# A change to a kernel

A Trainium2 kernel in raw Bass for eight cores. Each change is traced through the code before it is run; then its result is given, and at the end why.

## The inputs

From the reference program:

~~~python
kernel_name = 'mk_sandwich_d1_jaxref_1024_f1374e'
def setup_inputs(seed: int = 0):
    np.random.seed(seed)
    _w = jnp.asarray
    def _L0_attn_setup():
        import math
        import jax, jax.numpy as jnp
        import numpy as np
        D_MODEL = 1024
        N_HEADS = 16
        D_K = D_MODEL // N_HEADS
        EPS = 1e-06
        def _kernel_feats(data, P):
            norm = 1.0 / math.sqrt(math.sqrt(D_K))
            proj = jnp.einsum('bhnd,fd->bhnf', data * norm, P)
            return jax.nn.relu(proj) + 1e-06
        key = jax.random.key(seed)
        ks = jax.random.split(key, 10)
        B, N = (4, 8192)
        s = 1.0 / math.sqrt(D_MODEL)
        inp = {'x': jax.random.normal(ks[0], (B, N, D_MODEL), jnp.float32), 'Wq': jax.random.normal(ks[1], (D_MODEL, D_MODEL), jnp.float32) * s, 'bq': jnp.zeros((D_MODEL,), jnp.float32), 'Wk': jax.random.normal(ks[2], (D_MODEL, D_MODEL), jnp.float32) * s, 'bk': jnp.zeros((D_MODEL,), jnp.float32), 'Wv': jax.random.normal(ks[3], (D_MODEL, D_MODEL), jnp.float32) * s, 'bv': jnp.zeros((D_MODEL,), jnp.float32), 'Wo': jax.random.normal(ks[4], (D_MODEL, D_MODEL), jnp.float32) * s, 'bo': jnp.zeros((D_MODEL,), jnp.float32), 'P': jax.random.normal(ks[5], (D_K, D_K), jnp.float32)}
        return inp
    _L0_attn_in = _L0_attn_setup()
    def _L0_ffn_setup():
        import jax, jax.numpy as jnp
        import numpy as np
        MANT_BITS = 8
        _PWL_X = jnp.linspace(-4.0, 4.0, 33, dtype=jnp.float32)
        _PWL_Y = 0.5 * _PWL_X * (1.0 + jax.lax.erf(_PWL_X / jnp.sqrt(jnp.float32(2.0))))
        def float2fix(x, mantissa_bits):
            s = jnp.float32(2.0 ** mantissa_bits)
            q = jnp.round(x * s) / s
            return x + jax.lax.stop_gradient(q - x)
        def pwlin_gelu_basic(x, mantissa_bits_in, mantissa_bits_out):
            xq = float2fix(x, mantissa_bits_in)
            y = jnp.interp(xq, _PWL_X, _PWL_Y)
            y = jnp.where(xq > 4.0, xq, jnp.where(xq < -4.0, jnp.float32(0.0), y))
            return float2fix(y, mantissa_bits_out)
        key = jax.random.key(seed)
        k_x, k_w1, k_b1, k_w2, k_b2 = jax.random.split(key, 5)
        dim, ff_dim = (1024, 4096)
        B, S = (32, 512)
        sc1 = 1.0 / np.sqrt(dim)
        sc2 = 1.0 / np.sqrt(ff_dim)
        return {'x': jax.random.normal(k_x, (B, S, dim), dtype=jnp.float32), 'w1': jax.random.uniform(k_w1, (dim, ff_dim), jnp.float32, -sc1, sc1), 'b1': jax.random.uniform(k_b1, (ff_dim,), jnp.float32, -sc1, sc1), 'w2': jax.random.uniform(k_w2, (ff_dim, dim), jnp.float32, -sc2, sc2), 'b2': jax.random.uniform(k_b2, (dim,), jnp.float32, -sc2, sc2)}
    _L0_ffn_in = _L0_ffn_setup()
    _d = {
        "L0_attn_x": _L0_attn_in["x"],
        "L0_attn_Wq": _L0_attn_in["Wq"],
        "L0_attn_bq": _L0_attn_in["bq"],
        "L0_attn_Wk": _L0_attn_in["Wk"],
        "L0_attn_bk": _L0_attn_in["bk"],
        "L0_attn_Wv": _L0_attn_in["Wv"],
        "L0_attn_bv": _L0_attn_in["bv"],
        "L0_attn_Wo": _L0_attn_in["Wo"],
        "L0_attn_bo": _L0_attn_in["bo"],
        "L0_attn_P": _L0_attn_in["P"],
        "L0_ffn_w1": _L0_ffn_in["w1"],
        "L0_ffn_b1": _L0_ffn_in["b1"],
        "L0_ffn_w2": _L0_ffn_in["w2"],
        "L0_ffn_b2": _L0_ffn_in["b2"],
    }
    _x0 = _d["L0_attn_x"]
    _d["L0_attn_x"] = jax.random.normal(jax.random.fold_in(jax.random.key(seed), 1), (32, 2048, 1024), dtype=_x0.dtype)
    del _x0
    return _d
~~~

## The kernel

This version passes the check below. Parts that the changes do not touch are left out, as marked.

~~~python
import contextlib
import numpy as np
import ml_dtypes
import concourse.bass as bass
import concourse.mybir as mybir
from concourse.bass_utils import run_bass_kernel_spmd
F32 = mybir.dt.float32
BF16 = mybir.dt.bfloat16
I32 = mybir.dt.int32
AF = mybir.ActivationFunctionType
ALU = mybir.AluOpType
BFNP = ml_dtypes.bfloat16
AX = mybir.AxisListType.X
B, N, D, H, DK, FF = 32, 2048, 1024, 16, 64, 4096
NCORES = 8
BCORE = B // NCORES
NT = BCORE * N // 128
NBLK = NT // 2
# ... lines 19 to 24 stand in the diff
MAGIC = 49152.0
def build_program():
    nc = bass.Bass("TRN2", target_bir_lowering=False)
    def inp(name, shape, dt=F32):
        return nc.dram_tensor(name, shape, dt, kind="ExternalInput").ap()
    xin = inp("xin", [BCORE, N, D])
# ... lines 31 to 34 left out
    w1_d = inp("w1_d", [D, FF])
    w2_d = inp("w2_d", [FF, D])
# ... lines 37 to 42 left out
    b2_d = inp("b2_d", [1, D])
# ... lines 44 to 48 left out
    w2scr = nc.dram_tensor("w2scr", [128, 32 * D], BF16).ap()
    w1scr = nc.dram_tensor("w1scr", [128, 4 * FF], BF16).ap()
# ... lines 51 to 53 left out
    with es:
        sems = {}
        def sem(name):
            if name not in sems:
                sems[name] = es.enter_context(nc.semaphore("s_" + name))
            return sems[name]
        base = 16512
        KB = 1024
        def sb(name, kb, cols, dt):
            off = base + int(kb * KB)
            return nc.alloc_sbuf_tensor_at(name, [128, cols], dt, offset=off, align_bytes=32)[:]
# ... lines 65 to 68 left out
        w1 = sb("w1", 0, 8 * FF, BF16)
# ... lines 70 to 78 left out
        xr = [sb(f"xr{i}", k, D, F32) for i, k in enumerate((128, 132, 136, 140, 156, 160))]
        xn = [sb(f"xn{i}", 144 + 2 * i, D, BF16) for i in range(2)]
        xnT = [sb(f"xnT{i}", k, D, BF16).rearrange("p (c j) -> p c j", j=128)
               for i, k in enumerate((158, 152, 154, *range(0, 28, 2), 172.25, 148, 150, 156))]
# ... lines 83 to 94 stand in the diff
        ksbc = sb("ksbc", 198.5, D, BF16)
        mst = [sb(f"mst{i}", 200.5 + 2 * i, D, BF16) for i in range(2)]
# ... lines 97 to 103 left out
        qc = sb("qc", 207.375, 16, F32)
        den = [sb(f"den{i}", 207.4375 + i / 16, 16, F32) for i in range(2)]
# ... lines 106 to 115 stand in the diff
        qf = [sb(f"qf{i}", k, 8 * 256, BF16).rearrange("p (c j) -> p c j", j=256)
              for i, k in enumerate((164, 174.25))]
        xnF = [sb(f"xnF{i}", k, 8 * 256, BF16).rearrange("p (c j) -> p c j", j=256)
               for i, k in enumerate((178.25, 186.25))]
        xn2 = sb("xn2", 144, D, BF16)
# ... lines 121 to 127 stand in the diff
        rsA = sb("rsA", 206.5, NT, F32)
        st = sb("st", 206.75, 96, F32)
# ... lines 130 to 134 left out
        bk = [es.enter_context(nc.psum_tensor(f"bk{i}", [128, 512], F32)) for i in range(8)]
        bk = [b[:] for b in bk]
# ... lines 137 to 148 left out
        def m_evicted(s, c, hf):
            if s == BCORE - 1:
# ... lines 151 to 157 stand in the diff
        @block.tensor
        def _(pe):
            def transpose_x(t):
                pe.wait_ge(sem("xn"), t + 1)
# ... lines 162 to 192 left out
            def k_proj(t):
                for hf in range(2):
# ... lines 195 to 202 left out
                    if t >= 18:
                        pe.wait_ge(sem("qe"), 2 * (t - 18) + hf + 1)
# ... lines 205 to 213 left out
            def v_proj(t):
                for hf in range(2):
# ... lines 216 to 222 left out
                    elif s >= 0 and u == 1:
                        pe.wait_ge(sem("kso"), 2 * s + hf + 1)
# ... lines 225 to 233 left out
            def q_proj(r):
                if r == 0:
                    pe.wait_ge(sem("foldQ"), 16)
                for hf in range(2):
# ... lines 238 to 242 left out
                    i.then_inc(sem("qmm"), 1)
            def kv_acc(t):
# ... lines 245 to 250 left out
                if u == 0 and s:
                    pe.wait_ge(sem("kve"), 3 * s)
# ... lines 253 to 258 left out
                i.then_inc(sem("kvmm"), 1)
            def ksum_bc(s, t):
                if s < BCORE - 1:
# ... lines 262 to 271 stand in the diff
                    pe.wait_ge(sem("te"), 8)
                for c in range(8):
                    i = pe.transpose(psT[:, c * 128:c * 128 + 128], in_=kvb[:, c, :], identity=idb)
                i.then_inc(sem("kvtmm"), 1)
            def m_mm(s, c, t):
                for hf in range(2):
# ... lines 278 to 281 left out
                    if s < BCORE - 1:
# ... lines 283 to 290 stand in the diff
            def o_proj(J, s2):
                for hf in range(2):
                    if hf == 0 and s2 == 0:
                        pe.wait_ge(sem(f"f{J % 2}"), 16 * (J // 2 + 1))
                        if J % 8 == 0:
                            for k in range(4):
                                pe.wait_ge(sem(f"msb{k}"), 16 * (J // 8 + 1))
                    pe.wait_ge(sem("oseed"), 4 * J + 2 * s2 + hf + 1)
                    for c in range(8):
                        i = pe.matmul(FB[hf], lhsT=qf[J % 2][:, c, s2 * 128:s2 * 128 + 128],
                                      rhs=msb[:, c * D + hf * 512:c * D + hf * 512 + 512],
                                      start=False, stop=(c == 7), skip_group_check=True)
                    i.then_inc(sem("omm"), 1)
            def w1_mm(g, a):
                j, i = divmod(g, NQ)
                if i == 0 and a == 0:
                    pe.wait_ge(sem("t0"), 464 + 16 * j)
                    pe.wait_ge(sem("t1"), 464 + 16 * j)
                    if j == 0:
# ... lines 310 to 316 stand in the diff
                    fc = 4 * i + 2 * a + sub
                    for d in range(8):
                        ins = pe.matmul(HB[a][:, sub * 256:sub * 256 + 256],
                                        lhsT=w1[:, d * FF + fc * 128:d * FF + fc * 128 + 128],
# ... lines 321 to 323 left out
            def w2_mm(q):
                j, i = divmod(q, NQ)
                for n in range(4):
# ... lines 327 to 331 left out
                    for f in range(4):
                        pr = 2 * q + f // 2
                        if n == 0 and f % 2 == 0:
                            pe.wait_ge(sem(f"w{pr % 6}"), 16 * (pr // 6 + 1))
# ... lines 336 to 355 left out
            for t in range(1, NT + 17):
# ... lines 357 to 373 left out
                if (u == 1 and 0 <= s < BCORE - 1) or t == NT:
                    ksum_bc(s, t)
                if s >= 0 and u == 4:
# ... lines 377 to 391 stand in the diff
                    o_proj(J, 0)
                if g >= LAG:
                    w2_mm(g - LAG)
                if front and i == 4:
                    o_proj(J, 1)
        @block.vector
        def _(v):
            def cast_w(k, dst, src, landed):
                a = slice(2 * k * D, (2 * k + 1) * D)
                v.tensor_copy(out=dst[:, a], in_=src[:, a])._wait_ge(sem(landed), 16).then_inc(sem("castV"), 1)
# ... lines 402 to 408 left out
            def apply(t):
# ... lines 410 to 414 left out
                v.tensor_scalar(out=xn[t % 2], in0=xr[t % 4], scalar1=mv[:, 2 * t:2 * t + 1],
                                scalar2=rsA[:, t:t + 1], op0=ALU.subtract, op1=ALU.mult)._wait_ge(
                    sem("rs"), t + 1).then_inc(sem("xn"), 1)
# ... lines 418 to 420 left out
            def fold_out(n, dst):
                hf, d = divmod(n % 16, 8)
                v.tensor_copy(out=dst[:, d * D + hf * 512:d * D + hf * 512 + 512], in_=bk[n % 4])._wait_ge(
                    sem("foldmm"), n + 1).then_inc(sem("foldV"), 1)
            def k_add(t, hf):
                if t >= 2 and hf == 0:
                    v.wait_ge(sem("kvmm"), t - 1)
# ... lines 428 to 435 left out
            def ksum_diag(s):
                if s:
                    v.wait_ge(sem("kvtmm"), s)
                v.tensor_tensor(out=kvb, in0=idb.unsqueeze(1).to_broadcast([128, 8, 128]),
                                in1=kvs[:, :, 128:129].to_broadcast([128, 8, 128]), op=ALU.mult)._wait_ge(
                    sem("kve"), 3 * s + 3).then_inc(sem("dg"), 1)
            def ksum_out(s):
# ... lines 443 to 467 stand in the diff
                    v.wait_ge(sem("qc"), 2 * (r // 16) + 2)
                v.tensor_tensor(out=d, in0=d, in1=qc, op=ALU.add)._wait_ge(
                    sem("dsum"), r + 1).then_inc(sem("dadd"), 1)
                v.reciprocal(out=i, in_=d)._wait_ge(sem("dadd"), r + 1).then_inc(sem("drec"), 1)
# ... lines 472 to 479 stand in the diff
                if s == 0:
                    v.wait_ge(sem("c1"), 32)
                    v.wait_ge(sem("c4"), 16)
                v.wait_ge(sem("ksmm"), 2 * s + 2)
                for c in range(8):
                    i = v.scalar_tensor_tensor(out=kvb[:, c, :], in0=bvb[:, c * 128:c * 128 + 128],
                                               scalar=kvs[:, c, 128:129], in1=kvs[:, c, 0:128],
                                               op0=ALU.mult, op1=ALU.add)
                i.then_inc(sem("kvb"), 1)
                v.tensor_tensor(out=kvb, in0=kvb, in1=mskb.unsqueeze(1).to_broadcast([128, 8, 128]),
                                op=ALU.mult)._wait_ge(sem("kvb"), s + 1).then_inc(sem("mk"), 1)
            def kv_t_out(s):
                if s:
                    v.wait_ge(sem("mmm"), 16 * s)
                v.tensor_copy(out=kvT, in_=psT)._wait_ge(sem("kvtmm"), s + 1).then_inc(sem("kvT"), 1)
            def m_out(s, c):
# ... lines 496 to 498 left out
                v.tensor_copy(out=mst[c % 2][:, 512:1024], in_=bk[3])._wait_ge(
                    sem("mmm"), 2 * n + 2).then_inc(sem("me_v"), 1)
            def centre_wo(c):
# ... lines 502 to 504 left out
                v.reduce_sum(out=m, in_=a, axis=AX).then_inc(sem("cw"), 1)
                v.tensor_scalar(out=m, in0=m, scalar1=-1.0 / D, scalar2=None, op0=ALU.mult)._wait_ge(
# ... lines 507 to 509 left out
            def centre_bo():
                m = col(90)
                v.reduce_sum(out=m, in_=bot, axis=AX)._wait_ge(sem("bo"), 16).then_inc(sem("cb"), 1)
                v.tensor_scalar(out=m, in0=m, scalar1=-1.0 / D, scalar2=None, op0=ALU.mult)._wait_ge(
# ... lines 514 to 516 left out
            def x2_add(J, s2):
                m = 2 * J + s2
                v.wait_ge(sem(f"x{m % 6}"), x_landed(m))
                for hf in range(2):
                    a = xr[m % 6][:, hf * 512:hf * 512 + 512]
                    v.scalar_tensor_tensor(out=a, in0=FB[hf], scalar=col(50 + 5 * s2), in1=a,
                                           op0=ALU.mult, op1=ALU.add)._wait_ge(
                        sem("or"), 3 * m + 3).then_inc(sem("xres"), 1)
            def x2_norm(J, s2):
                m = 2 * J + s2
                v.wait_ge(sem(f"t{1 - s2}" if m else "t0"), 464 + 16 * ((m - 1) // 2))
                v.tensor_scalar(out=xn2, in0=xr[m % 6], scalar1=mv[:, 2 * m:2 * m + 1],
                                scalar2=col(60 + 5 * s2), op0=ALU.subtract, op1=ALU.mult)._wait_ge(
                    sem("r2"), 4 * m + 4).then_inc(sem("xa"), 1)
# ... lines 531 to 559 left out
            def y_add(j, s2):
                m = 2 * j + s2
                v.tensor_tensor(out=rr[s2], in0=rr[s2], in1=xr[m % 6], op=ALU.add)._wait_ge(
                    sem("nrm"), m + 1).then_inc(sem("add"), 1)
            v.memset(one, 1.0).then_inc(sem("vinit"), 1)
# ... lines 565 to 569 left out
            v.tensor_scalar(out=pbf, in0=pbf, scalar1=CNORM, scalar2=None,
                            op0=ALU.mult).then_inc(sem("pbf"), 1)
            v.tensor_copy(out=bkx.rearrange("p (c j) -> p c j", c=8),
                          in_=bkn.unsqueeze(2).to_broadcast([128, 8, 128])).then_inc(sem("bkx"), 1)
            v.tensor_copy(out=bqx.rearrange("p (c j) -> p c j", c=8),
                          in_=bqn.unsqueeze(2).to_broadcast([128, 8, 128])).then_inc(sem("bqx"), 1)
# ... lines 576 to 605 left out
            apply(2)
# ... lines 607 to 633 stand in the diff
                    v.tensor_scalar(out=b1s, in0=b1s, scalar1=256.0, scalar2=None,
                                    op0=ALU.mult).then_inc(sem("b1s"), 1)
# ... lines 636 to 641 left out
                if 0 <= s < BCORE - 1 and 5 <= u < 13:
# ... lines 643 to 658 stand in the diff
                front = J < NBLK
                q = g - LAG
                if front and i == 4:
                    x2_add(J, 0)
                if 1 <= g <= NG:
                    gelu_d(g - 1)
                    gelu_p(g - 1)
                if front and i == 5:
                    x2_norm(J, 0)
                    x2_add(J, 1)
                if front and i == 6:
                    x2_norm(J, 1)
                if j and i in (5, 6):
                    y_add(j - 1, i - 5)
# ... lines 673 to 678 stand in the diff
                    for n in range(4):
# ... lines 680 to 683 left out
        def _(a):
            def cast_w(k, dst, src, landed):
                b = slice((2 * k + 1) * D, (2 * k + 2) * D)
                a.copy(out=dst[:, b], in_=src[:, b])._wait_ge(sem(landed), 16).then_inc(sem("castS"), 1)
            def fold_k_out(n):
                hf, d = divmod(n, 8)
                a.copy(out=wkp[:, d * D + hf * 512:d * D + hf * 512 + 512], in_=bk[n % 4])._wait_ge(
                    sem("foldmm"), n + 1).then_inc(sem("foldS"), 1)
            def fold_q_out(n):
                hf, d = divmod(n, 8)
                a.copy(out=wqp[:, d * D + hf * 512:d * D + hf * 512 + 512], in_=bk[n % 2])._wait_ge(
                    sem("foldqmm"), n + 1).then_inc(sem("foldQ"), 1)
            def v_out(t):
                for hf in range(2):
                    if t >= 2 and hf == 0:
                        a.wait_ge(sem("kvmm"), t - 1)
                    a.copy(out=vt[t % 2][:, hf * 4:hf * 4 + 4, 0:128], in_=chunks(bk[2 + hf]))._wait_ge(
                        sem("vmm"), 2 * t + hf + 1).then_inc(sem("ve"), 1)
            def q_seed(r):
                t = r + 17
# ... lines 704 to 720 stand in the diff
                    a.wait_ge(sem("mk"), s)
                for i, n in enumerate((3, 3, 2)):
                    a.copy(out=kvs[:, 3 * i:3 * i + n, :],
                           in_=bk[5 + i][:, 0:129 * n].rearrange("p (c j) -> p c j", j=129))._wait_ge(
                        sem("kvmm"), 16 * s + 16).then_inc(sem("kve"), 1)
            def m_out(s, c):
# ... lines 727 to 730 left out
                for hf in range(2 if last else 1):
                    a.copy(out=mst[c % 2][:, hf * 512:hf * 512 + 512], in_=bk[(4 if last else 2) + hf])._wait_ge(
                        sem("mmm"), 2 * n + hf + 1).then_inc(sem("me_s"), 1)
            def o_seed(J, s2):
                for hf in range(2):
                    if J == 0 and s2 == 0:
                        a.wait_ge(sem("ve"), 2 * NT)
                        a.wait_ge(sem("cb"), 3)
                    elif s2 == 0:
                        a.wait_ge(sem("xres"), 4 * J - 1 + hf)
                    else:
                        a.wait_ge(sem("xres"), 4 * J + hf + 1)
                    a.copy(out=FB[hf], in_=bot[:, hf * 512:hf * 512 + 512]).then_inc(sem("oseed"), 1)
            def acc_seed(j, n):
                hf = n % 2
                if j == 0:
                    if n == 0:
                        a.wait_ge(sem("b2"), 16)
                        a.wait_ge(sem("me_s"), 40)
                        a.wait_ge(sem("qe"), 2 * NT)
                else:
                    a.wait_ge(sem("dr"), 4 * (j - 1) + n + 1)
                a.copy(out=ACC[n], in_=b2t[:, hf * 512:hf * 512 + 512]).then_inc(sem("aseed"), 1)
            def o_square(J, s2):
# ... lines 755 to 770 left out
            def x2_square(J, s2):
                m = 2 * J + s2
                if s2 or J < 2:
                    a.wait_ge(sem("sq"), m + 1)
                else:
                    a.wait_ge(sem("sq3"), 2 * J - 2)
                if m >= 2:
                    a.wait_ge(sem("r2"), 4 * (m - 2) + 4)
                a.wait_ge(sem("xres"), 2 * m + 2)
                a.activation(out=junk, in_=xr[m % 6], func=AF.Square,
                             accum_out=col(56 + 5 * s2)).then_inc(sem("sq2"), 1)
# ... lines 782 to 794 left out
            def y_norm(j, s2):
                m = 2 * j + s2
                o = 28 + 9 * s2
                a.activation(out=rr[s2], in_=rr[s2], func=AF.Identity, scale=col(o + 7),
                             bias=col(o + 8))._wait_ge(sem("fr"), 7 * m + 7).then_inc(sem("nrm"), 1)
            def gelu_k(g, h):
                i = g % NQ
# ... lines 802 to 807 stand in the diff
                for sub in range(2):
                    fc = 4 * i + 2 * h + sub
                    o = h * 512 + sub * 256
                    ins = a.activation(out=kbuf[g % 2][:, o:o + 256], in_=HB[h][:, sub * 256:sub * 256 + 256],
                                       func=AF.Identity, scale=256.0, bias=b1s[:, fc:fc + 1])
                    if sub == 0:
                        ins._wait_ge(sem("w1mm"), 2 * g + h + 1)
# ... lines 815 to 821 stand in the diff
                             bias=c_seg)._wait_ge(sem("kk"), 2 * g + 2).then_inc(sem("seg"), 1)
            def gelu_y01(g):
                if g >= 2:
                    a.wait_ge(sem("z"), g - 1)
                a.activation(out=y0b[g % 2], in_=segb, func=AF.Gelu, scale=0.25)._wait_ge(
# ... lines 827 to 832 left out
            for hf in range(2):
                a.copy(out=bqb[:, hf * 512:hf * 512 + 512], in_=bk[hf])._wait_ge(
# ... lines 835 to 841 left out
                fold_k_out(n)
# ... lines 843 to 857 stand in the diff
                    fold_q_out(2 * (t - 6))
# ... lines 859 to 888 stand in the diff
                if g < NG:
# ... lines 890 to 892 left out
                if front and i == 5:
                    o_square(J, 1)
# ... lines 895 to 916 left out
        def _(p):
            def rstd(t):
                ve = col(24 + t % 4)
                p.tensor_scalar(out=ve, in0=mv[:, 2 * t + 1:2 * t + 2], scalar1=1.0, scalar2=EPS_LN,
                                op0=ALU.mult, op1=ALU.add)._wait_ge(sem("mv"), t + 1).then_inc(sem("ve1"), 1)
                p.tensor_tensor(out=rsA[:, t:t + 1], in0=ve, in1=c_half, op=ALU.pow)._wait_ge(
                    sem("ve1"), t + 1).then_inc(sem("rs"), 1)
            def o_rstd(J, s2):
                m = 2 * J + s2
                o = 46 + 5 * s2
                if m >= 2:
                    p.wait_ge(sem("xres"), 2 * (m - 2) + 2)
                p.tensor_tensor(out=col(o + 2), in0=col(o), in1=col(o + 1), op=ALU.add)._wait_ge(
                    sem("sq"), m + 1).then_inc(sem("or"), 1)
                p.tensor_scalar(out=col(o + 3), in0=col(o + 2), scalar1=1.0 / D, scalar2=EPS_LN, op0=ALU.mult,
                                op1=ALU.add)._wait_ge(sem("or"), 3 * m + 1).then_inc(sem("or"), 1)
                p.tensor_tensor(out=col(o + 4), in0=col(o + 3), in1=c_half, op=ALU.pow)._wait_ge(
                    sem("or"), 3 * m + 2).then_inc(sem("or"), 1)
            def x2_rstd(J, s2):
                m = 2 * J + s2
                o = 56 + 5 * s2
                mean = mv[:, 2 * m:2 * m + 1]
                if m >= 2:
                    p.wait_ge(sem("xa"), m - 1)
                p.tensor_tensor(out=col(o + 1), in0=mean, in1=mean, op=ALU.mult).then_inc(sem("r2"), 1)
                p.tensor_scalar(out=col(o + 2), in0=col(o), scalar1=1.0 / D, scalar2=EPS_LN, op0=ALU.mult,
                                op1=ALU.add)._wait_ge(sem("sq2"), m + 1).then_inc(sem("r2"), 1)
                p.tensor_tensor(out=col(o + 3), in0=col(o + 2), in1=col(o + 1), op=ALU.subtract)._wait_ge(
                    sem("r2"), 4 * m + 2).then_inc(sem("r2"), 1)
                p.tensor_tensor(out=col(o + 4), in0=col(o + 3), in1=c_half, op=ALU.pow)._wait_ge(
                    sem("r2"), 4 * m + 3).then_inc(sem("r2"), 1)
            def y_rstd(j, s2):
# ... lines 949 to 956 left out
                p.tensor_tensor(out=col(o + 5), in0=col(o + 4), in1=col(o + 4), op=ALU.mult)._wait_ge(
                    sem("fr"), 7 * m + 2).then_inc(sem("fr"), 1)
                p.tensor_scalar(out=col(o + 6), in0=col(o + 2), scalar1=1.0 / D, scalar2=EPS_LN, op0=ALU.mult,
# ... lines 960 to 962 left out
                p.tensor_tensor(out=col(o + 7), in0=col(o + 6), in1=c_half, op=ALU.pow)._wait_ge(
# ... lines 964 to 969 stand in the diff
            p.wait_ge(sem("castV"), 8)
# ... lines 971 to 974 left out
            for t in range(1, NT):
                if t + 4 < NT:
                    rstd(t + 4)
# ... lines 978 to 997 stand in the diff
                front = J < NBLK
                if j and i in (3, 4):
                    y_rstd(j - 1, i - 3)
                if front and i == 5:
                    o_rstd(J, 1)
# ... lines 1003 to 1009 left out
        def _(y):
# ... lines 1011 to 1013 left out
            def load_x(t):
                if t >= 4:
                    y.wait_ge(sem("xn"), t - 3)
                y.dma_start(out=xr[t % 4], in_=xtile[t]).then_inc(sem(f"x{t % 4}"), 16)
            def transpose_x(t):
                if t >= 21:
                    y.wait_ge(sem("qmm"), 2 * (t - 21) + 2)
                y.wait_ge(sem("xn"), t + 1)
                y.dma_start_transpose(out=xnT[t % 21], in_=xn[t % 2]).then_inc(x_turned(t)[0], 16)
# ... lines 1023 to 1029 stand in the diff
                y.dma_start(out=mscr[s, :, c * D:c * D + D], in_=mst[c % 2]).then_inc(sem(f"m{c % 2}"), 16)
            def load_q(J):
                if J >= 2:
                    y.wait_ge(sem("omm"), 4 * (J - 2) + 4)
# ... lines 1034 to 1047 stand in the diff
            def load_m(s, k):
                a = slice(2 * k * D, 2 * k * D + 2 * D)
# ... lines 1050 to 1056 left out
            def load_w2(n):
                o = (n % 16) * 2 * D
                if n == 0:
# ... lines 1060 to 1066 stand in the diff
                    y.wait_ge(sem("w2mm"), w2_read((n - 6) // 2))
                y.dma_start(out=w2r[n % 6], in_=w2scr[:, o:o + 2 * D]).then_inc(sem(f"w{n % 6}"), 16)
            def y_store(j, s2):
                m = 2 * j + s2
                y.wait_ge(sem("add"), m + 1)
                y.dma_start(out=ytile[m], in_=rr[s2]).then_inc(sem(f"o{s2}"), 16)
# ... lines 1073 to 1088 left out
            for t in range(1, NT + 18):
                s, u = divmod(t, 16)
                s -= 1
                if t == 3:
                    y.dma_start(out=bvb, in_=bvb_d).then_inc(sem("c4"), 16)
                    y.wait_ge(sem("castV"), 8)
                    y.wait_ge(sem("castS"), 8)
                if t in (3, 4, 6, 8):
                    k = (3, 4, 6, 8).index(t)
# ... lines 1098 to 1100 left out
                                in_=rows(wo_t)[:, 2 * k:2 * k + 2, :]).then_inc(sem(f"wo{k}"), 16)
                if t + 7 < NT:
# ... lines 1103 to 1147 stand in the diff
                front = J < NBLK
                q = g - LAG
                if front and i == 7 and J + 1 < NBLK:
                    load_x2(2 * J + 2)
                    load_x2(2 * J + 3)
# ... lines 1153 to 1209 left out
~~~

## The check

Each version is built for the chip and then run in the instruction-level simulator with its race detector on. The run must end, and the outputs must be finite and agree with the reference within bounds. A version can fail by a data race, a semaphore race, a deadlock, NaN or inf, wrong values, a read of memory that it has not written, or a refusal by the build. The simulator fills memory that was never written with NaN and refuses most reads of bytes that still belong to an earlier tile. The race detector takes semaphore waits and drains, with what follows from them, as order. Queue order serves between TensorE's matmuls and transposes, except in the row-tile case below; on another engine it does not order a compute instruction's write after an earlier compute instruction's read, whatever the distance. It also counts as data races, when nothing orders them, two engines on one PSUM bank and 32-partition quadrant, reads included; two matmuls from different row tiles of one tiling mode into one bank and quadrant; and two Pool instructions in which different Q7 cores both read or both write the same 16 partitions, the cores being counted from each operand's start partition. A wait on an engine's compute instruction covers its earlier compute instructions. Most reads of SBUF or PSUM bytes last written under another tensor's name are refused, padding included.

## Change 1, to the kernel above

~~~diff
--- before.py
+++ after.py
@@ -19,6 +19,7 @@
 NQ = 8
 LAG = 3
 NG = NBLK * NQ
+TAIL = NT - 16
 CNORM = float(DK ** -0.25)
 EPS_LN = 1e-5
 EPS_ATT = 1e-6
@@ -83,12 +84,12 @@
         kf = [sb(f"kf{i}", 160 + 2 * i, D, BF16) for i in range(2)]
         vt = [sb(f"vt{i}", 164 + 2080 * i / KB, 8 * 130, BF16).rearrange("p (c j) -> p c j", j=130)
               for i in range(2)]
-        qr = [sb(f"qr{i}", 168.25 + 2 * i, D, BF16) for i in range(2)]
-        prod = [sb(f"prod{i}", k, D, F32) for i, k in enumerate((28, 186.25))]
-        qn = [sb(f"qn{i}", 174.25 + 2 * i, D, BF16) for i in range(2)]
+        qr = [sb(f"qr{i}", k, D, BF16) for i, k in enumerate((168.25, 170.25, 136, 138))]
+        prod = [sb(f"prod{i}", k, D, F32) for i, k in enumerate((28, 160, 190.25))]
+        qn = [sb(f"qn{i}", k, D, BF16) for i, k in enumerate((174.25, 176.25, 140, 142))]
         bkb = sb("bkb", 178.25, D, F32)
-        bqb = sb("bqb", 182.25, D, F32)
-        bvb = sb("bvb", 186.25, D, F32)
+        bvb = sb("bvb", 182.25, D, F32)
+        bqb = sb("bqb", 186.25, D, F32)
         kvs = sb("kvs", 190.25, 8 * 129, F32).rearrange("p (c j) -> p c j", j=129)
         kvb = sb("kvb", 194.5, D, BF16).rearrange("p (c j) -> p c j", j=128)
         kvT = sb("kvT", 196.5, D, BF16)
@@ -106,10 +107,10 @@
         rden = [sb(f"rden{i}", 207.5625 + i / 16, 16, F32) for i in range(2)]
         msb = sb("msb", 64, 8 * D, BF16)
         w2r = [sb(f"w2r{i}", k, 2 * D, BF16) for i, k in enumerate((80, 84, 88, 92, 190.25, 194.5))]
-        y0b = [sb(f"y0b{i}", 96 + 4 * i, D, F32) for i in range(2)]
-        y1b = sb("y1b", 104, D, F32)
-        rr = [sb(f"rr{i}", 112 + 4 * i, D, F32) for i in range(2)]
-        kbuf = [sb(f"kbuf{i}", 120 + 4 * i, D, I32) for i in range(2)]
+        rr = [sb(f"rr{i}", 96 + 4 * i, D, F32) for i in range(2)]
+        y0b = [sb(f"y0b{i}", 112 + 4 * i, D, F32) for i in range(2)]
+        y1b = sb("y1b", 120, D, F32)
+        kbuf = [sb(f"kbuf{i}", k, D, I32) for i, k in enumerate((124, 200.5))]
         jbi = sb("jbi", 148, D, I32)
         jbf = jbi.bitcast(F32)
         segb = sb("segb", 168.25, D, I32)
@@ -121,7 +122,7 @@
         junk = sb("junk", 146, D, BF16)
         yb = [sb(f"yb{i}", k, D, BF16) for i, k in enumerate((172.25, 182.25, 184.25))]
         bot = sb("bot", 152, D, F32)
-        b2t = sb("b2t", 108, D, F32)
+        b2t = sb("b2t", 104, D, F32)
         idb = sb("idb", 204.5, 128, BF16)
         one = sb("one", 204.75, 128, BF16)
         mv = sb("mv", 206, 2 * NT, F32)
@@ -151,7 +152,17 @@
                 return sem("me_s"), 24 + 2 * c + hf + 1
             return sem("me_v" if hf else "me_s"), 8 * s + c + 1
         def q_banks(r):
-            return (6, 7) if r >= NT - 15 and r % 2 else (0, 1)
+            if r < TAIL or r % 2:
+                return (0, 1)
+            return (6, 7) if r < NT - 2 else (4, 5)
+        def q_feat(r):
+            return qr[r % 2 + (2 if r >= TAIL else 0)]
+        def q_scaled(r):
+            return qn[r % 2 + (2 if r >= TAIL else 0)]
+        def q_prod(r):
+            if r >= TAIL and r % 2 == 0:
+                return prod[1]
+            return prod[2 if r >= NT - 7 else 0]
         def x_turned(t):
             return sem(f"t{t % 2}"), 16 * ((t - 8) // 2 + 1)
         block = es.enter_context(nc.Block())
@@ -262,10 +273,12 @@
                     pe.wait_ge(sem("ve"), 2 * t + 2)
                 pe.wait_ge(sem("dg"), s + 1)
                 for hf in range(2):
-                    pe.matmul(bk[(2 if s < BCORE - 1 else 6) + hf], lhsT=one,
+                    pe.matmul(bk[(2 if s < BCORE - 1 else 4) + hf], lhsT=one,
                               rhs=kvb[:, 4 * hf:4 * hf + 4, :], start=True, stop=True).then_inc(sem("ksmm"), 1)
             def kv_transpose(s):
                 pe.wait_ge(sem("mk"), s + 1)
+                if s == BCORE - 1:
+                    pe.wait_ge(sem("kso"), 2 * BCORE)
                 if s:
                     pe.wait_ge(sem("kvT"), s)
                 else:
@@ -283,8 +296,6 @@
                         pe.wait_ge(sem("ve"), 2 * t + hf + 1)
                     elif c:
                         pe.wait_ge(*m_evicted(s, c - 1, hf))
-                    elif hf:
-                        pe.wait_ge(sem("kve"), 3 * s + 1)
                     i = pe.matmul(bk[(2 if s < BCORE - 1 else 4) + hf], lhsT=kvT[:, c * 128:c * 128 + 128],
                                   rhs=wo[:, c * D + hf * 512:c * D + hf * 512 + 512], start=True, stop=True)
                     i.then_inc(sem("mmm"), 1)
@@ -310,7 +321,7 @@
                         pe.wait_ge(sem("gw1"), 256)
                         pe.wait_ge(sem("w1l"), 64)
                 if g == 0:
-                    pe.wait_ge(sem("qe"), 2 * NT - 1 + a)
+                    pe.wait_ge(sem("qe"), 2 * (NT - 4) + a + 1)
                 else:
                     pe.wait_ge(sem("kk"), 2 * (g - 1) + a + 1)
                 for sub in range(2):
@@ -377,15 +388,18 @@
                     kv_transpose(s)
                 if s >= 0 and 5 <= u < 13:
                     m_mm(s, u - 5, t)
+                if t == NT + 5:
+                    o_proj(0, 0)
                 if t == NT + 8:
-                    o_proj(0, 0)
-                if t == NT + 11:
                     o_proj(0, 1)
+                if t >= NT + 14:
+                    w1_mm(t - NT - 14, 0)
+                    w1_mm(t - NT - 14, 1)
             for g in range(NG + LAG):
                 j, i = divmod(g, NQ)
                 J = j + 1
                 front = J < NBLK
-                if g < NG:
+                if LAG <= g < NG:
                     w1_mm(g, 0)
                     w1_mm(g, 1)
                 if front and i == 3:
@@ -443,25 +457,29 @@
                 if s:
                     v.wait_ge(sem("prod"), 16 * s)
                     v.wait_ge(sem("dsum"), 16 * s)
+                for hf in range(2):
+                    v.tensor_copy(out=ksbc[:, hf * 512:hf * 512 + 512],
+                                  in_=bk[(2 if s < BCORE - 1 else 4) + hf])._wait_ge(
+                        sem("ksmm"), 2 * s + hf + 1).then_inc(sem("kso"), 1)
+            def ksum_eps(s):
+                if s:
                     v.wait_ge(sem("dadd"), 16 * s)
-                for hf in range(2):
-                    v.tensor_copy(out=ksbc[:, hf * 512:hf * 512 + 512],
-                                  in_=bk[(2 if s < BCORE - 1 else 6) + hf])._wait_ge(
-                        sem("ksmm"), 2 * s + hf + 1).then_inc(sem("kso"), 1)
                 v.reduce_sum(out=qc, in_=ksbc.rearrange("p (h j) -> p h j", h=16), axis=AX)._wait_ge(
                     sem("kso"), 2 * s + 2).then_inc(sem("qc"), 1)
                 v.tensor_scalar(out=qc, in0=qc, scalar1=EPS_ATT, scalar2=EPS_ATT, op0=ALU.mult,
                                 op1=ALU.add)._wait_ge(sem("qc"), 2 * s + 1).then_inc(sem("qc"), 1)
             def q_den(r):
-                if r:
-                    v.wait_ge(sem("dsum"), r)
-                if r % 16 == 0:
-                    v.wait_ge(sem("kso"), 2 * (r // 16) + 2)
-                pr = prod[r >= NT - 14]
-                v.tensor_tensor(out=pr, in0=qr[r % 2], in1=ksbc, op=ALU.mult)._wait_ge(
-                    sem("qe"), 2 * r + 2).then_inc(sem("prod"), 1)
-                v.reduce_sum(out=den[r % 2], in_=pr.rearrange("p (h j) -> p h j", h=16),
-                             axis=AX)._wait_ge(sem("prod"), r + 1).then_inc(sem("dsum"), 1)
+                if r < TAIL:
+                    if r:
+                        v.wait_ge(sem("dsum"), r)
+                    if r % 16 == 0:
+                        v.wait_ge(sem("kso"), 2 * (r // 16) + 2)
+                    v.tensor_tensor(out=q_prod(r), in0=q_feat(r), in1=ksbc, op=ALU.mult)._wait_ge(
+                        sem("qe"), 2 * r + 2).then_inc(sem("prod"), 1)
+                if r >= 2:
+                    v.wait_ge(sem("drec"), r - 1)
+                v.reduce_sum(out=den[r % 2], in_=q_prod(r).rearrange("p (h j) -> p h j", h=16), axis=AX)._wait_ge(
+                    *((sem("prod"), r + 1) if r < TAIL else (sem("prodP"), r - TAIL + 1))).then_inc(sem("dsum"), 1)
             def q_norm(r):
                 d, i = den[r % 2], rden[r % 2]
                 if r % 16 == 0:
@@ -472,8 +490,8 @@
                 if r >= 2:
                     v.wait_ge(sem(f"q{r % 2}"), 16 * (r // 2))
                 heads = "p (h j) -> p h j"
-                v.scalar_tensor_tensor(out=qn[r % 2].rearrange(heads, h=16),
-                                       in0=qr[r % 2].rearrange(heads, h=16), scalar=EPS_ATT,
+                v.scalar_tensor_tensor(out=q_scaled(r).rearrange(heads, h=16),
+                                       in0=q_feat(r).rearrange(heads, h=16), scalar=EPS_ATT,
                                        in1=i.unsqueeze(2).to_broadcast([128, 16, 64]), op0=ALU.add,
                                        op1=ALU.mult)._wait_ge(sem("drec"), r + 1).then_inc(sem("qn"), 1)
             def kv_mask(s):
@@ -607,27 +625,44 @@
             apply(3)
             evac(2)
             stats(4)
-            for t in range(1, NT + 18):
+            for t in range(1, NT + 16):
                 s, u = divmod(t, 16)
                 s -= 1
                 if u == 2 and 0 <= s < BCORE - 1:
                     ksum_out(s)
+                    ksum_eps(s)
+                if t == NT + 2:
+                    kv_mask(s)
+                if t == NT + 4:
+                    kv_t_out(s)
+                if t == NT + 7:
+                    x2_add(0, 0)
+                if t == NT + 8:
+                    x2_norm(0, 0)
+                if t == NT + 10:
+                    x2_add(0, 1)
+                if t == NT + 11:
+                    x2_norm(0, 1)
                 if t >= 18:
                     q_den(t - 18)
+                if t == NT:
+                    ksum_diag(s)
+                if t == NT + 1:
+                    ksum_out(s)
                 if 1 < t < NT:
                     k_add(t, 0)
                 if t >= 18:
                     q_norm(t - 18)
+                if t == NT + 1:
+                    ksum_eps(s)
                 if 1 < t < NT:
                     k_add(t, 1)
                     k_floor(t)
-                if (u == 1 and 0 <= s < BCORE - 1) or t == NT:
+                if u == 1 and 0 <= s < BCORE - 1:
                     ksum_diag(s)
-                if t == NT + 1:
-                    ksum_out(s)
-                if s >= 0 and u == 3:
+                if 0 <= s < BCORE - 1 and u == 3:
                     kv_mask(s)
-                if s >= 0 and u == 4:
+                if 0 <= s < BCORE - 1 and u == 4:
                     kv_t_out(s)
                 if t == 3:
                     v.wait_ge(sem("c1"), 32)
@@ -643,16 +678,8 @@
                     m_out(s, u - 5)
                 if 4 <= t < 12:
                     centre_wo(t - 4)
-                if t == NT + 4:
+                if t == NT - 1:
                     centre_bo()
-                if t == NT + 10:
-                    x2_add(0, 0)
-                if t == NT + 12:
-                    x2_norm(0, 0)
-                if t == NT + 13:
-                    x2_add(0, 1)
-                if t == NT + 15:
-                    x2_norm(0, 1)
             for g in range(NG + LAG):
                 j, i = divmod(g, NQ)
                 J = j + 1
@@ -673,6 +700,9 @@
                 if 1 <= g <= NG:
                     gelu_z(g - 1)
                     gelu_y(g - 1)
+                if 1 <= g <= 2:
+                    q_den(NT - 3 + g)
+                    q_norm(NT - 3 + g)
                 if g < NG:
                     gelu_j(g)
                 if g >= LAG and q % NQ == NQ - 1:
@@ -704,17 +734,25 @@
                 for hf in range(2):
                     if t < NT:
                         a.wait_ge(sem("ka"), 2 * t + hf + 1)
-                    elif r == NT - 15:
-                        a.wait_ge(sem("kso"), 2 * BCORE - 1 + hf)
+                    elif r == TAIL - 1:
+                        a.wait_ge(sem("qe"), 2 * (r - 1) + hf + 1)
+                    elif r == TAIL:
+                        a.wait_ge(sem("kve"), 3 * BCORE)
+                    elif r == NT - 2:
+                        a.wait_ge(sem("me_s"), 40)
                     else:
-                        a.wait_ge(sem("qe"), 2 * (r - 2 if r >= NT - 13 else NT - 16 if r == NT - 14 else r - 1) + hf + 1)
+                        a.wait_ge(sem("qe"), 2 * (r - 2) + hf + 1)
                     a.copy(out=bk[q_banks(r)[hf]],
                            in_=bqb[:, hf * 512:hf * 512 + 512]).then_inc(sem("qseed"), 1)
             def q_out(r):
                 for hf in range(2):
+                    if r == TAIL:
+                        a.wait_ge(sem("xn"), NT)
                     if r >= 2 and hf == 0:
                         a.wait_ge(sem("qn"), r - 1)
-                    a.activation(out=qr[r % 2][:, hf * 512:hf * 512 + 512], in_=bk[q_banks(r)[hf]],
+                        if r - 2 >= TAIL:
+                            a.wait_ge(sem("prodP"), r - 2 - TAIL + 1)
+                    a.activation(out=q_feat(r)[:, hf * 512:hf * 512 + 512], in_=bk[q_banks(r)[hf]],
                                  func=AF.Relu)._wait_ge(sem("qmm"), 2 * r + hf + 1).then_inc(sem("qe"), 1)
             def kv_out(s):
                 if s:
@@ -802,6 +840,9 @@
                 if h == 0:
                     if g == 0:
                         a.wait_ge(sem("b1s"), 1)
+                    if g == 1:
+                        a.wait_ge(sem("m0"), 256)
+                        a.wait_ge(sem("m1"), 256)
                     if g >= 2:
                         a.wait_ge(sem("j"), g - 1)
                         a.wait_ge(sem("seg"), g - 1)
@@ -815,7 +856,7 @@
                 ins.then_inc(sem("kk"), 1)
             def gelu_seg(g):
                 if g == 0:
-                    a.wait_ge(sem("qn"), NT)
+                    a.wait_ge(sem("qn"), TAIL)
                 else:
                     a.wait_ge(sem("y1"), g)
                 a.activation(out=segb, in_=kbuf[g % 2], func=AF.Identity, scale=1.0 / 64.0,
@@ -843,15 +884,13 @@
             for k in range(4):
                 cast_w(k, wv, wvf, f"lv{k}")
             v_out(0)
-            for t in range(1, NT + 17):
+            for t in range(1, NT + 15):
                 s, u = divmod(t, 16)
                 s -= 1
                 if t == 17:
                     a.wait_ge(sem("bqe"), 2)
-                if 17 <= t <= NT + 2:
+                if 17 <= t <= NT:
                     q_seed(t - 17)
-                if NT + 2 <= t < NT + 16:
-                    q_seed(t - 16)
                 if t < NT:
                     v_out(t)
                 if 6 <= t < 14:
@@ -859,30 +898,35 @@
                     fold_q_out(2 * (t - 6) + 1)
                 if t == NT:
                     kv_out(s)
+                if t >= NT:
+                    q_seed(t - 16)
+                if t == NT + 6:
+                    o_square(0, 0)
+                if t == NT + 9:
+                    o_square(0, 1)
+                if t == NT + 10:
+                    x2_square(0, 1)
                 if t >= 17:
                     q_out(t - 17)
                 if 0 <= s < BCORE - 1 and u == 0:
                     kv_out(s)
                 if s >= 0 and 5 <= u < 13:
                     m_out(s, u - 5)
+                if t == NT + 4:
+                    o_seed(0, 0)
                 if t == NT + 7:
-                    o_seed(0, 0)
-                if t == NT + 9:
-                    o_square(0, 0)
-                if t == NT + 10:
                     o_seed(0, 1)
-                if t == NT + 11:
                     x2_square(0, 0)
-                if t == NT + 12:
-                    o_square(0, 1)
-                if t == NT + 14:
-                    x2_square(0, 1)
             for g in range(NG + LAG):
                 j, i = divmod(g, NQ)
                 J = j + 1
                 front = J < NBLK
+                if g == 1:
+                    q_seed(NT - 1)
                 if 1 <= g <= NG:
                     gelu_y01(g - 1)
+                if 1 <= g <= 2:
+                    q_out(NT - 3 + g)
                 if i == (3 if j else 2) and j < NBLK:
                     for n in range(4):
                         acc_seed(j, n)
@@ -964,6 +1008,25 @@
                     sem("fr"), 7 * m + 5).then_inc(sem("fr"), 1)
                 p.tensor_tensor(out=col(o + 8), in0=col(o + 4), in1=col(o + 7), op=ALU.mult)._wait_ge(
                     sem("fr"), 7 * m + 6).then_inc(sem("fr"), 1)
+            def cast_w1(n):
+                i, k = divmod(n, 4)
+                dst = w1[:, 4 * FF + i * FF:] if i < 4 else w1scr[:, (i - 4) * FF:]
+                r = (i + 4) % 8 * 128
+                p.dma_start(out=dst[:, k * D:k * D + D],
+                            in_=w1_d[r:r + 128, k * D:k * D + D]).then_inc(sem("gw1" if i < 4 else "gw1s"), 16)
+            def cast_w2(n):
+                p.dma_start(out=w2scr[:, n * D:n * D + D],
+                            in_=w2_d[n * 128:n * 128 + 128, :]).then_inc(sem("gw2"), 16)
+            def q_product(r):
+                if r == TAIL:
+                    p.wait_ge(sem("kvmm"), NT)
+                    p.wait_ge(sem("kso"), 2 * BCORE)
+                else:
+                    p.wait_ge(sem("dsum"), r - 1)
+                if r == NT - 7:
+                    p.wait_ge(sem("mk"), BCORE)
+                p.tensor_tensor(out=q_prod(r), in0=q_feat(r), in1=ksbc, op=ALU.mult)._wait_ge(
+                    sem("qe"), 2 * r + 2).then_inc(sem("prodP"), 1)
             p.wait_ge(sem("vinit"), 5)
             for t in range(5):
                 rstd(t)
@@ -978,20 +1041,21 @@
                 if t == 16:
                     p.wait_ge(sem("foldqmm"), 16)
                     p.wait_ge(sem("cw"), 24)
-                if 16 <= t < 48:
-                    i, k = divmod(t - 16, 4)
-                    dst = w1[:, 4 * FF + i * FF:] if i < 4 else w1scr[:, (i - 4) * FF:]
-                    r = (i + 4) % 8 * 128
-                    p.dma_start(out=dst[:, k * D:k * D + D],
-                                in_=w1_d[r:r + 128, k * D:k * D + D]).then_inc(sem("gw1" if i < 4 else "gw1s"), 16)
-                if 20 <= t < 52:
-                    i = t - 20
-                    p.dma_start(out=w2scr[:, i * D:i * D + D],
-                                in_=w2_d[i * 128:i * 128 + 128, :]).then_inc(sem("gw2"), 16)
-            o_rstd(0, 0)
-            x2_rstd(0, 0)
-            o_rstd(0, 1)
-            x2_rstd(0, 1)
+                if 12 <= t < 60 and t % 3 < 2:
+                    cast_w2((t - 12) // 3 * 2 + t % 3)
+                if 16 <= t < 62 and (t - 16) % 3 < 2:
+                    cast_w1((t - 16) // 3 * 2 + (t - 16) % 3)
+            for t in range(NT, NT + 18):
+                if t >= NT + 2:
+                    q_product(t - 18)
+                if t == NT + 6:
+                    o_rstd(0, 0)
+                if t == NT + 7:
+                    x2_rstd(0, 0)
+                if t == NT + 9:
+                    o_rstd(0, 1)
+                if t == NT + 10:
+                    x2_rstd(0, 1)
             for g in range(NG):
                 j, i = divmod(g, NQ)
                 J = j + 1
@@ -1023,7 +1087,7 @@
             def q_store(r):
                 y.wait_ge(sem("qn"), r + 1)
                 y.dma_start(out=qscr[r // 2, r % 2 * 128:r % 2 * 128 + 128, :],
-                            in_=qn[r % 2]).then_inc(sem(f"q{r % 2}"), 16)
+                            in_=q_scaled(r)).then_inc(sem(f"q{r % 2}"), 16)
             def m_store(s, c):
                 for hf in range(2):
                     y.wait_ge(*m_evicted(s, c, hf))
@@ -1034,14 +1098,17 @@
                 elif J == 0:
                     y.wait_ge(sem("kvmm"), NT)
                 for k in range(2):
-                    y.wait_ge(sem(f"q{k}"), 512 if J == 1 else 16 * (J + 1))
+                    y.wait_ge(sem(f"q{k}"), 16 * (TAIL // 2) if J == 1 else 16 * (J + 1))
                 y.dma_start_transpose(out=qf[J % 2], in_=qscr[J]).then_inc(sem(f"f{J % 2}"), 16)
             def load_x2(m):
                 if m >= 6:
                     y.wait_ge(sem("add"), m - 5)
                 elif m >= 4:
                     y.wait_ge(sem("qmm"), 128)
-                    y.wait_ge(sem("kvmm"), NT)
+                    y.wait_ge(sem("dsum"), NT)
+                elif m >= 2:
+                    y.wait_ge(sem("q0"), 512)
+                    y.wait_ge(sem("q1"), 512)
                 else:
                     y.wait_ge(sem("xn"), NT)
                 y.dma_start(out=xr[m % 6], in_=xtile[m]).then_inc(sem(f"x{m % 6}"), 16)
@@ -1060,7 +1127,7 @@
                     y.wait_ge(sem("gw2"), 512)
                     y.wait_ge(sem("vmm"), 2 * NT)
                 elif n == 4:
-                    y.wait_ge(sem("mk"), BCORE)
+                    y.wait_ge(sem("dsum"), NT)
                 elif n == 5:
                     y.wait_ge(sem("mmm"), 64)
                 if n >= 6:
@@ -1103,45 +1170,47 @@
                     load_x(t + 7)
                 if 8 <= t + 2 < NT:
                     transpose_x(t + 2)
-                if t == NT:
-                    for m in range(4):
-                        load_x2(m)
+                if t == NT - 2:
                     y.wait_ge(sem("qmm"), 90)
                     y.dma_start(out=bot, in_=bo_d.to_broadcast([128, D])).then_inc(sem("bo"), 16)
+                if t == NT:
                     for k in range(4):
                         load_m(0, k)
-                if t == NT + 1:
                     load_q(0)
-                    for n in range(4):
-                        load_w2(n)
-                if t in (NT + 2, NT + 6, NT + 10, NT + 13):
-                    i = (NT + 2, NT + 6, NT + 10, NT + 13).index(t)
+                    for m in range(2):
+                        load_x2(m)
+                if t in (NT + 2, NT + 6, NT + 10, NT + 12):
+                    i = (NT + 2, NT + 6, NT + 10, NT + 12).index(t)
                     if i == 0:
                         y.wait_ge(sem("gw1s"), 256)
                     y.wait_ge(sem("qmm"), 2 * (48 + 4 * i if i < 3 else 58) + 2)
                     if i == 3:
-                        y.wait_ge(sem("dsum"), NT - 14)
+                        y.wait_ge(sem("dsum"), NT - 8)
                     y.dma_start(out=w1[:, i * FF:i * FF + FF],
                                 in_=w1scr[:, i * FF:i * FF + FF]).then_inc(sem("w1l"), 16)
                 if t >= 18:
                     q_store(t - 18)
                 if s >= 0 and 5 <= u < 13:
                     m_store(s, u - 5)
-                if t == NT + 4:
-                    load_w2(4)
-                if t in (NT + 13, NT + 16):
-                    s2 = (t - NT - 13) // 3
+                if t in (NT + 3, NT + 5):
+                    load_w2(t - NT - 3)
+                    load_w2(t - NT - 2)
+                if t in (NT + 8, NT + 11):
+                    s2 = (t - NT - 8) // 3
                     if s2 == 0:
                         y.wait_ge(sem("ka"), 2 * NT)
                     y.wait_ge(sem("xa"), s2 + 1)
                     y.dma_start_transpose(out=xnF[0][:, :, s2 * 128:s2 * 128 + 128],
                                           in_=xn2).then_inc(sem(f"t{s2}"), 16)
-                if t == NT + 13:
-                    load_w2(5)
-            y.wait_ge(sem("qmm"), 2 * NT)
-            y.dma_start(out=b2t, in_=b2_d.to_broadcast([128, D])).then_inc(sem("b2"), 16)
-            load_q(1)
-            y.wait_ge(sem("mk"), BCORE)
+                if t == NT + 9:
+                    load_q(1)
+                if t == NT + 16:
+                    y.wait_ge(sem("qmm"), 2 * NT)
+                    y.dma_start(out=b2t, in_=b2_d.to_broadcast([128, D])).then_inc(sem("b2"), 16)
+            load_w2(4)
+            load_w2(5)
+            for m in (2, 3):
+                load_x2(m)
             for g in range(NG + LAG):
                 j, i = divmod(g, NQ)
                 J = j + 1
~~~

### Trace

**Step 1. Hunks, in order.**
- Constants: `TAIL = NT - 16`. With NT=64 that is 48. NG=256, BCORE=4.
- Buffers: `qr`/`qn` gain slots 2 and 3 at 136–144 KB (over `xr[2]`, `xr[3]`). `prod` moves to 28, 160, 190.25. `bvb` and `bqb` swap. `rr`, `y0b`, `y1b`, `kbuf`, `b2t` move.
- Helpers: `q_banks` (0,1)/(6,7)/(4,5), `q_feat`, `q_scaled`, `q_prod`.
- PE: last `ksum_bc` to banks 4/5; `kv_transpose` gains a `kso` wait; `m_mm` drops a `kve` wait; `w1_mm(0)` waits `qe` of row 60; `o_proj(0,*)` and `w1_mm(0..2)` move into the front loop.
- DVE: `ksum_eps` split off; `q_den` waits on `prodP` for r>=48; block 0's x2 work is earlier; rows 62 and 63 go to g=1,2.
- ACT: `q_seed`/`q_out` tail, `gelu_k`, `gelu_seg` waits, moved o/x2 work.
- Pool: `cast_w1`, `cast_w2`, `q_product`, a new spacing of the casts, a tail loop.
- Sync: `load_q`, `load_x2`, `load_w2` waits and a new order of loads.

**Step 2. New slots over `xr`.** `q_out(48)` writes `qr[2]` at 136 KB, where `apply(62)` read `xr[2]`. Is that ordered? `if r == TAIL: a.wait_ge(sem("xn"), NT)` covers all 64 applies. `q_norm(48)` writes `qn[2]` over `xr[3]` on the engine that read it, and its own `_wait_ge(sem("drec"), r + 1)` is a completion wait that covers the earlier apply. The reloads of `xr[2]`, `xr[3]` wait `q0` and `q1` for 512, which is 32 stores of 16 each. Both are ordered.

**Step 3. `prod`.** Slot 1 lies on `kf`; `q_product(48)` waits `kvmm` 64. Slot 2 lies on `kvs` and is first used at r=57, where Pool waits `mk` 4, after `kv_mask(3)` has read `kvs`. Slot 0 is last used at r=55. The w1 load over it (24–32 KB) waits `dsum` NT-8=56, meaning reductions 0..55. `xr[5]` and `w2r[4]` wait `dsum` 64. The reuse distances agree.

**Step 4. PSUM tail.** Row 47 uses banks 0/1, 48 uses 6/7, 49 uses 0/1, 62 uses 4/5, 63 uses 0/1. `q_seed(48)` waits `kve` 12, so `kv_out(3)` has left 5–7. Rows 49..61 wait `qe` of r-2, which has the same banks, and row 62 waits `me_s` 40 = 24+16. `w1_mm(0)` waits `qe` 121 and 122, row 60's halves, the last in 6/7. The definitions of `HB`, `FB`, `ACC` are not printed; the old wait on row 63, then in 6/7, fits HB on 6/7. `ksum_bc(3)` writes 4/5 after `dg` 4, which follows `kve` 12. Without the removed `kve` wait, does `m_mm` overwrite an unread bank 5? `kv_transpose` waits `kso` 8 earlier on the same PE queue, so no.

**Step 5. Gelu buffers.** `segb` lies on `qr[0]`, `qr[1]`, last read for row 47; `qn` 48 covers it. `kbuf[1]` lies on `mst`; `gelu_k(1)` waits `m0` and `m1` for 256, which is 16 stores each. `load_q(1)` writes over `qn[0]`, `qn[1]` after 16*24=384, the stores of rows 46 and 47. All three counts match.

**Step 6. Pool casts, trips by hand.** Are all 32 pieces of each weight still issued?

`cast_w2`: `12 <= t < 60 and t % 3 < 2`. t=12→0, 13→1, 15→2, 16→3, …, 57→30, 58→31. This is sixteen whole triples, so 32 DMAs and `gw2` 512. Complete.

`cast_w1`: `16 <= t < 62 and (t - 16) % 3 < 2`, argument `(t - 16) // 3 * 2 + (t - 16) % 3`. First trips: t=16→0, 17→1, 18 skipped, 19→2, 20→3. Middle: t=40→16 (24//3*2+0), 41→17. Last: t=58→28, 59→29, 60 skipped, 61→30. Piece 31 needs (t-16)=46, so t=62, and `t < 62` excludes it. By count: 46 values of t, less 15 skipped (18, 21, …, 60), give 31 calls.

**Step 7. What piece 31 feeds.** In `cast_w1`, n=31 gives i=7, k=3, destination `w1scr`, semaphore `gw1s`. Pieces 0..15 raise `gw1` to 256, as `w1_mm` needs. Pieces 16..30 are 15 DMAs, so `gw1s` stops at 15*16=240.

The only printed waiter is on the sync queue at t=NT+2: `if i == 0: y.wait_ge(sem("gw1s"), 256)`. Could another line supply the missing 16? `cast_w1` is new in this change, so no unchanged unseen line can call it. The removed inline DMA was the earlier source, and its range `16 <= t < 48` gave exactly 32. The Pool tail loop (NT..NT+17) issues no cast. The Trainium skill's DMA page says that a completed DMA adds 16 in all and that only the full count means that the data landed; 240 never becomes 256.

**Step 8. Consequence.** The sync queue stops at t=66, before `q_store(48)` in that same iteration. `q_norm(50)` then waits `q0` for 16*25=400, which no store supplies, so DVE stops. The `w1l` loads are never issued, and `w1_mm(0)` waits `w1l` 64 on PE. No other queue can release the sync engine.

**Step 9. Remaining places.** Block 0's chain is `o_seed(0,0)` ACT NT+4, `o_proj` PE NT+5, `o_square` ACT NT+6, `o_rstd` Pool NT+6, `x2_add` DVE NT+7, then `o_seed(0,1)` ACT NT+7. It runs forward with no cycle of its own. `bot` is loaded at NT-2 behind `qmm` 90 (row 44), and `centre_bo` at NT-1 waits `bo`. That order is consistent.

**Step 10. Weighing.** The buffer and bank moves traced in steps 2 to 5 each have a closing wait in the printed lines. The cast loop is one trip short, and the wait on `gw1s` needs the full count. This holds on every schedule, with no wrong data needed first. The forecast is a hang: the sync queue waits for 256 while the semaphore rests at 240.

Verdict before the run: it deadlocks (chance of passing: 3 in 100).

### Result

The version deadlocked.

~~~text
DeadlockException: Deadlock detected!
simulate(): machine quiescent with 9 timeline(s) still parked — deadlock:
  Core 0: SP is stuck at I-30919 (EventSemaphore, just before kernel.py:1189): s_gw1s (Sem225) is 240 and must be >= 256. Everything found on this core that adds to it has run; PL I-29304 (DMACopy, kernel.py:1015) is the last in program order.
  Core 0: PL is stuck at I-29315 (TensorTensor, kernel.py:1028): s_qe (Sem133) is 104 and must be >= 106. ACT I-24719 (Activation, kernel.py:755) would add 1, but comes 2 instructions after I-24717, where ACT is stuck; 23 more instructions would add to it.
  Core 0: DVE is stuck at I-21037 (EventSemaphore, just before kernel.py:493): s_q0 (Sem193) is 384 and must be >= 400. SP I-30923 (DMACopy, kernel.py:1089) would add 16, but comes 4 instructions after I-30919, where SP is stuck; 7 more instructions would add to it.
  Core 0: PE is stuck at I-4584 (EventSemaphore, just before kernel.py:299): s_me_s (Sem140) is 24 and must be >= 25. ACT I-24722 (TensorCopy, kernel.py:770) would add 1, but comes 5 instructions after I-24717, where ACT is stuck; 15 more instructions would add to it.
  Core 0: ACT is stuck at I-24717 (EventSemaphore, just before kernel.py:755): s_qn (Sem190) is 50 and must be >= 51. DVE I-21038 (TensorScalarPtr, kernel.py:493) would add 1, but comes 1 instruction after I-21037, w
~~~

## Trying a fix

Steps 6 and 7 found this fault. SP's "s_gw1s (Sem225) is 240 and must be >= 256" is 15 DMAs from pieces 16..30; `t < 62` drops piece 31. The waits on `qe`, `q0`, `me_s` and `qn` follow from it. The message is cut at ACT. A repair must issue piece 31.

~~~diff
--- before.py
+++ after.py
@@ -1044,5 +1044,5 @@
                 if 12 <= t < 60 and t % 3 < 2:
                     cast_w2((t - 12) // 3 * 2 + t % 3)
-                if 16 <= t < 62 and (t - 16) % 3 < 2:
+                if 16 <= t < 63 and (t - 16) % 3 < 2:
                     cast_w1((t - 16) // 3 * 2 + (t - 16) % 3)
             for t in range(NT, NT + 18):
~~~

At t=62 the argument is 46 // 3 * 2 + 46 % 3 = 31, so 32 pieces are issued and `gw1s` reaches 16*16=256; the loop runs to t=63, so the trip exists. `gw2` already reaches 512. The wait of 256 again covers the whole of `w1scr`. The risk is a second fault in the tail that the hang hid, in the moved buffers or banks; their printed waits agree, so it weighs little. Chance of passing: 89 in 100.

The patched version passed the check.

The run confirms that the missing piece was the only thing that stopped the check. The patch cures the fault: all 32 pieces are issued again, the wait on `gw1s` is untouched, and the new spacing of the casts, the moved buffers and the tail stay. It gives up nothing of the change. The buffer and bank hunks were not tested alone, and the patched version was not run on a chip.

## Why change 1 failed

The deciding rule is arithmetic over the code's own loop: a wait for a full count needs every DMA behind that count, and the Trainium skill's DMA page has a completed DMA add 16. Before the change, `16 <= t < 48` issued one piece on each t, so no skip could cut off the last. A chip would hang too (not run): the skill's page on hangs lists unsatisfiable semaphore waits as a cause.

The trace in hindsight. Step 1 has one false item, which does not bear on the verdict: `o_proj(0, 0)` and `o_proj(0, 1)` were already in the front loop, at NT+8 and NT+11, and only move earlier in it, to NT+5 and NT+8; `w1_mm(0..2)` alone moves into it. Steps 6 and 7 decided it, and they hold. Step 8's chain through `q0` also matches the message, but PE parks on `me_s` before it reaches the `w1l` wait that the step mentions. Step 4 rested partly on left-out lines, the definitions of `HB`, `FB` and `ACC`. The failing run settles only the hang; the buffer and bank moves of steps 2 to 5 are covered for the simulator by the patched version, which differs in one bound.

To carry over. When a change respaces DMA issues over a loop with a skip condition, enumerate the last trips and compare issues times 16 with every wait on that semaphore.
